# A change to a kernel

A Trainium2 kernel in raw Bass. Each change is traced through the code before it is run; then its result is given, and at the end why.

## The inputs

From the reference program:

~~~python
kernel_name = 'mk_perceiver_d2_seqx_r2_3526b6'
~~~

The reference program's inputs, by name, type and shape:

~~~text
x: float32 [1, 512, 512]
ctx_1024: float32 [1, 8192, 512]
L0_attn_W_in: float32 [2048, 512]
L0_attn_w_conv: float32 [1024, 4]
L0_attn_b_conv: float32 [1024]
L0_attn_W_x: float32 [1056, 1024]
L0_attn_W_dt: float32 [1024, 1024]
L0_attn_b_dt: float32 [1024]
L0_attn_A_log: float32 [1024, 16]
L0_attn_D: float32 [1024]
L0_attn_W_out: float32 [512, 1024]
L0_ffn_w1: float32 [2048, 512]
L0_ffn_conv_w: float32 [2048, 1, 3]
L0_ffn_conv_b: float32 [2048]
L0_ffn_w2: float32 [512, 2048]
L1_xattn_Wq: float32 [512, 512]
L1_xattn_Wkv: float32 [512, 1024]
L1_xattn_Wout: float32 [512, 512]
L1_xattn_gm: float32 [512]
L1_xattn_bm: float32 [512]
L1_xattn_gl: float32 [512]
L1_xattn_bl: float32 [512]
L1_attn_gamma: float32 [512]
L1_attn_w_qkv: float32 [512, 3072]
L1_attn_temperature: float32 [16, 1, 1]
L1_attn_w_out: float32 [1024, 512]
L1_ffn_router_w: float32 [8, 512]
L1_ffn_rg: float32 [8, 512, 2048]
L1_ffn_ru: float32 [8, 512, 2048]
L1_ffn_rd: float32 [8, 2048, 512]
L1_ffn_sg: float32 [512, 4096]
L1_ffn_su: float32 [512, 4096]
L1_ffn_sd: float32 [4096, 512]
~~~

## The kernel

This version passes the check below. Parts that the changes do not touch are left out, as marked.

~~~python
import concourse.bass as bass
import concourse.mybir as mybir
from contextlib import ExitStack
STOP = 6
F32 = mybir.dt.float32
F32R = mybir.dt.float32r
BF16 = mybir.dt.bfloat16
ACT = mybir.ActivationFunctionType
ALU = mybir.AluOpType
AX = mybir.AxisListType
P = 128
T = 512
D = 512
TT, DT = T // P, D // P
BANK = 512
LN_EPS = 1e-5
CTX = 8192
# ... lines 18 to 30 left out
NH, DK = 8, 64
PAIRS = NH // 2
KT = 4
KEYS = KT * P
KCHUNKS = CTX // KEYS + 1
# ... lines 36 to 52 left out
    def __init__(self, sem, base=0):
        self.sem, self.base = sem, base
# ... lines 55 to 57 left out
    def __init__(self, sems, units, per, before=None, evacuated=True, loads=True):
# ... lines 59 to 69 left out
    last = IB // 2 - 1
# ... lines 71 to 79 left out
class Map:
    def __init__(self, nc, start, end):
        self.nc, self.at, self.end = nc, start, end
    def __call__(self, name, shape, dtype=F32):
# ... lines 84 to 88 left out
        assert self.at <= self.end, (name, self.at, self.end)
# ... lines 90 to 93 left out
def build(nc, a, out):
    ctx = ExitStack()
    with ctx:
        def sem(name):
            return ctx.enter_context(nc.semaphore(name))
# ... lines 99 to 117 left out
        s1 = Map(nc, lasting.end, 229344)
# ... lines 119 to 126 left out
        base = lasting.end
# ... lines 128 to 208 left out
        pT_hi = s4("pT_hi", [P, KT, T], F32R)
        pT_lo = s4("pT_lo", [P, KT, T], F32R)
        wq_raw = Map(nc, at, s4.at)("wq_raw", [P, DT, D])
        at = s4.at
        rows4 = s4("rows4", [P, KT, D])
# ... lines 214 to 219 left out
        mv4 = s4("mv4", [P, KT, 2])
        rs4, ve4 = s4("rs4", [P, KT]), s4("ve4", [P, KT])
# ... lines 222 to 225 left out
        drop = s4("drop", [P, 2, TT])
# ... lines 227 to 278 left out
        before = s6("before", [P, P])
# ... lines 280 to 285 left out
        ps = ctx.enter_context(nc.psum_tensor("ps", [P, 8, BANK], F32))
# ... lines 287 to 290 left out
        pool_passed, dve_passed = sem("pool_passed"), sem("dve_passed")
# ... lines 292 to 309 left out
        dt_abs, dt_e, dt_l, dt_v, dt_ready = (sem(n) for n in ("dt_abs", "dt_e", "dt_l", "dt_v", "dt_ready"))
# ... lines 311 to 313 left out
        sc_decay, sc_drive, sc_scan, sc_read, sc_y = (sem(n) for n in ("sc_decay", "sc_drive", "sc_scan", "sc_read", "sc_y"))
        wo_loaded = [sem(f"wo_loaded{s}") for s in range(2)]
        wo_T, wo_hi, wo_lo = sem("wo_T"), sem("wo_hi"), sem("wo_lo")
# ... lines 317 to 333 left out
                    (sc_decay, IB * NS), (wo_hi, IB), (y_hi_ready, IB)],
            "dve": [(s1_chi, CHUNKS), (s1_cTlo, CHUNKS), (s1_ahi, CHUNKS), (conv_step, IB * TAPS), (dl_lo_ready, IB), (dt_v, IB),
                    (dt_ready, IB), (sc_scan, IB * NS), (sc_read, IB * SGS), (wo_lo, IB), (y_sum, IB), (y_gate, IB)],
            "pool": [(s1_clo, CHUNKS), (s1_alo, CHUNKS), (xc_hi_ready, IB), (xc_lo_ready, IB), (sc_drive, IB * SGS),
                     (y_lo_ready, IB), (pad_zero, 1)],
            "dma": [(w_loaded[w][c], 16) for w in range(2) for c in range(W_CHUNKS)],
        }
        def again(engine, *names):
            return [Signal(*retired[engine].pop(0)) for _ in names]
        (w4_q_loaded, w4_kv_loaded, w4_out_loaded, rows_loaded) = again("dma", "w4_q", "w4_kv", "w4_out", "rows")
        w4_loaded = [w4_q_loaded, w4_kv_loaded, w4_out_loaded]
        a4_T, q_mm, k_mm, v_mm, s4_sim, s4_pT, s4_pv, s4_oT, s4_out = again(
            "pe", "a4_T", "q_mm", "k_mm", "v_mm", "sim", "pT", "pv", "oT", "out")
        w4_hi, a4_hi, q_hi_ready, k_hi, v_hi, s4_exp, s4_alpha, s4_phi, s4_o = again(
# ... lines 348 to 356 stand in the diff
        retire("pe", (a4_T, KCHUNKS * DT), (q_mm, PAIRS), (k_mm, KCHUNKS * PAIRS), (v_mm, KCHUNKS * KT),
               (s4_sim, units4 * TT), (s4_pT, units4 * KT), (s4_pv, units4), (s4_oT, units4))
        retire("act", (w_rounded, 2 * W_CHUNKS), (xq_ready, TT), (wq_copied, 2 * HB), (xq_copied, DT), (scale_ready, 2),
# ... lines 360 to 366 stand in the diff
        w5_hi, x5_sq, p5_hi, p5_sq, t5_exp, s5_exp, a5_hi, o5_hi = again(
            "act", "w_hi", "x_sq", "p_hi", "p_sq", "t_exp", "exp", "a_hi", "o_hi")
        n5_sqrt = Signal(sem("n5_sqrt"))
        w5_lo, g5_ready, p5_lo, n5_read, s5_shift, s5_bd, a5_lo, o5_lo, s5_x = again(
            "dve", "w_lo", "gamma", "p_lo", "read", "shift", "bd", "a_lo", "o_lo", "x")
        x5_rn, n5_rs, bd_zero = again("pool", "rn", "rs", "zero")
        retire("pe", (p5_mm, UNITS), (n5_sum, 2 * XCB), (s5_sim, 2), (a5_T, 2), (o5_mm, XPAIRS), (s5_out, 1),
               (diag_sum, 2), (max_T, 1), (w_total, 1), (s3_out, 1), (s4_out, 1))
        retire("act", (w4_hi, 3), (a4_hi, KCHUNKS * DT), (q_hi_ready, 2 * NH), (k_hi, KCHUNKS * NH), (v_hi, KCHUNKS * KT),
               (s4_exp, units4 * TT), (s4_alpha, units4), (s4_phi, units4 * KT), (s4_o, units4))
        retire("dve", (w4_lo, 3), (rows_read, (KCHUNKS - 1) * KT), (rows_stats, (KCHUNKS - 1) * KT), (a4_aff, KCHUNKS * DT),
               (q_lo_ready, 2 * NH), (k_lo, KCHUNKS * NH), (v_lo, KCHUNKS * KT), (s4_chunkmax, units4 * TT), (s4_max, units4 * TT),
               (s4_plo, units4 * KT), (s4_halves, units4))
        retire("pool", (x5_rn, 2), (n5_rs, 1), (bd_zero, 1))
        retire("dma", (w4_q_loaded, 16), (w4_kv_loaded, 16), (w4_out_loaded, 16), (rows_loaded, 16 * (KCHUNKS - 1)),
               (bc_loaded, 64), (bc_stored, 16))
        rw_loaded, rgu_l0, rgu_l1, rd_l0, rd_l1, sh_l0, sh_l1 = again("dma", "rw", "rgu0", "rgu1", "rd0", "rd1", "sh0", "sh1")
        rgu_loaded, rd_loaded, sh_loaded = [rgu_l0, rgu_l1], [rd_l0, rd_l1], [sh_l0, sh_l1]
        rw_T, m_iota, m_logits, m_pos, m_xg, m_rT, r_mm, s_g, s_u, r_down, s_down, s6_out = again(
            "pe", "rw_T", "iota", "logits", "pos", "xg", "rT", "r_mm", "s_g", "s_u", "r_down", "s_down", "out")
        rw_hi, x6_sq, m_exp, m_xg_out, sh_hi, r_silu, s_silu, s_ahi, eo_done = again(
            "act", "rw_hi", "x_sq", "exp", "xg_out", "sh_hi", "r_silu", "s_silu", "s_ahi", "eo")
        rw_lo, m_shift, m_mask, m_disp, m_rT_out, sh_lo, r_mul, s_mul, s_alo, s6_x = again(
            "dve", "rw_lo", "shift", "mask", "disp", "rT_out", "sh_lo", "r_mul", "s_mul", "s_alo", "x")
        tri_made, x6_r, m_weighed = again("pool", "tri", "r", "weighed")
# ... lines 392 to 400 left out
        def _(sp):
# ... lines 402 to 472 left out
            sp.dma_start(rows4[:], key_rows[0]).then_inc(rows_loaded.sem, 16)
            with sp.Fori(1, KCHUNKS - 1) as g:
                sp.wait_ge(*a4_T((g + 1) * DT))
                sp.dma_start(rows4[:], key_rows[g]).then_inc(rows_loaded.sem, 16)
            sp.wait_ge(*a4_T(KCHUNKS * DT))
# ... lines 478 to 538 left out
        def _(pool):
# ... lines 540 to 554 left out
            def s1_front(q, m):
                n = q * ROUND + m
                pool.wait_ge(s1_chi, n + 1)
                nc.gpsimd.tensor_tensor(ctx_lo[:, m % 4], ctx_raw[:, m // GROUP % 2, m % GROUP],
                                        ctx_hi[:, m % 4].bitcast(F32), ALU.subtract).then_inc(s1_clo, 1)
            def s1_back(q, m):
                n = q * ROUND + m
                pool.wait_ge(s1_ahi, n + 1)
                nc.gpsimd.tensor_tensor(act_lo[:, m % 2], act[:, m % 2], act_hi[:, m % 2].bitcast(F32),
                                        ALU.subtract).then_inc(s1_alo, 1)
# ... lines 565 to 578 left out
            def split_conv(q, last):
                for k in range(2):
# ... lines 581 to 584 left out
                    pool.sem_inc(pool_passed, 1)
                    nc.gpsimd.tensor_tensor(xc_lo[:, ob], x_conv[:, ob], xc_hi[:, ob].bitcast(F32),
                                            ALU.subtract).then_inc(xc_lo_ready, 1)
# ... lines 588 to 590 left out
            def scan_pool(q, first, last):
                for b in range(2):
                    ib = q * 2 + b
                    for g in range(SGS):
                        n = ib * SGS + g
                        wait_from(pool, sc_scan, (n - 1) * SG)
                        pool.sem_inc(pool_passed, 1)
                        nc.gpsimd.tensor_tensor(drive[:, g % 2], x_conv[:, ib].unsqueeze(1).to_broadcast([P, SG, T]),
                                                b_all[:, g * SG:(g + 1) * SG], ALU.mult).then_inc(sc_drive, 1)
                        if g == 3 and not (first and b == 0):
                            split_rows(ib - 1)
            def split_rows(ib):
                pool.wait_ge(y_hi_ready, ib + 1)
                nc.gpsimd.tensor_tensor(y_lo[:], y_gated[:], y_hi[:].bitcast(F32), ALU.subtract).then_inc(y_lo_ready, 1)
# ... lines 605 to 607 left out
                return
            pool.wait_ge(s2_x, TT)
            nc.gpsimd.memset(pre_conv[:], 0.0).then_inc(edge_zero, 1)
            ln_scale(2)
            if STOP < 4:
                return
            ln_scale(3)
            nc.gpsimd.memset(neg_max[:], 3.0e38).then_inc(s4_init.sem, 1)
            nc.gpsimd.memset(total[:], 0.0).then_inc(s4_init.sem, 1)
            nc.gpsimd.memset(acc[:], 0.0).then_inc(s4_init.sem, 1)
            ln_scale(4)
            def affine_lo(c, dts=range(DT)):
                for dt in dts:
# ... lines 621 to 637 stand in the diff
                pool.wait_ge(*s4_halves(u + 1))
                pool.wait_ge(*s4_scaled((u + 1) * 3))
                nc.gpsimd.tensor_tensor(acc[:, h], acc[:, h], o_sum[:, h % 2], ALU.add).then_inc(s4_acc.sem, 1)
            def attend_pool(c, first, last):
                for h in range(NH):
                    u = c * NH + h
                    b = h % 2
                    pool.wait_ge(*s4_max((u + 1) * TT))
                    nc.gpsimd.tensor_tensor(drop[:, b], neg_new[:, b], neg_max[:, h], ALU.subtract).then_inc(s4_drop.sem, 1)
                    pool.wait_ge(*s4_drop(u + 1))
                    pool.sem_inc(pool_passed, 1)
                    nc.gpsimd.tensor_copy(neg_max[:, h], neg_new[:, b]).then_inc(s4_kept.sem, 1)
                    pool.wait_ge(*s4_alpha(u + 1))
                    if not first:
                        pool.wait_ge(*s4_acc(u - (NH - 1)))
                    nc.gpsimd.tensor_tensor(acc[:, h], acc[:, h], alpha[:, b].unsqueeze(2).to_broadcast([P, TT, DK]),
                                            ALU.mult).then_inc(s4_scaled.sem, 1)
                    nc.gpsimd.tensor_tensor(total[:, h], total[:, h], alpha[:, b], ALU.mult).then_inc(s4_scaled.sem, 1)
                    pool.wait_ge(*s4_scaled(u * 3 + 2))
                    nc.gpsimd.tensor_tensor(total[:, h], total[:, h], row_sum[:, b], ALU.add).then_inc(s4_scaled.sem, 1)
                    if not (first and h < 3):
# ... lines 659 to 665 stand in the diff
            with pool.Fori(1, KCHUNKS - 1) as c:
                attend_pool(c, False, False)
            attend_pool(KCHUNKS - 1, False, True)
            for h in range(NH - 3, NH):
                accumulate((KCHUNKS - 1) * NH + h, h)
            if STOP < 5:
                return
            pool.wait_ge(*s4_x(TT))
            nc.gpsimd.memset(attn_bd[:], 0.0).then_inc(bd_zero.sem, 1)
            ln_scale(5)
            pool.wait_ge(*x5_sq(TT))
            nc.gpsimd.tensor_scalar(sum_sq[:], sum_sq[:], TINY, None, ALU.max).then_inc(x5_rn.sem, 1)
            pool.wait_ge(*x5_rn(1))
# ... lines 679 to 700 left out
        def _(act_e):
            def ln_evacuate(r):
                for dt in range(DT):
                    act_e.wait_ge(xT_psum, DT * r + dt + 1)
                    nc.scalar.activation(xT_hi[:, dt], ps[:, dt], ACT.Copy).then_inc(xT_hi_ready, 1)
            ln_evacuate(0)
            def s1_front(q, m):
                n = q * ROUND + m
                act_e.wait_ge(s1_T, n + 1)
                nc.scalar.activation(ctxT_hi[:, m % 2], ps[:, m % 2], ACT.Copy).then_inc(s1_cThi, 1)
# ... lines 711 to 732 left out
            def weight_hi(st, n, m):
                act_e.wait_ge(*st.T(n + 1))
                nc.scalar.activation(wT_hi[:, m % 2], ps[:, m % 2], ACT.Copy).then_inc(st.hi.sem, 1)
            def x_turn(q, last):
                for k in range(2):
# ... lines 738 to 741 left out
                    nc.scalar.activation(x_in[:, n, TAPS - 1:], ps[:, 2 + k], ACT.Copy).then_inc(st_x.evac.sem, 1)
# ... lines 743 to 758 left out
            nc.scalar.activation(bc_rows[:], ps[:, 2], ACT.Copy).then_inc(st_bc.evac.sem, 1)
            def wx_turn(q, last):
                for m in range(4):
                    if not (last and m == 3):
                        weight_hi(st_wx, q * 4 + m + 1, m + 1)
                    if m % 2:
                        ob = q * 2 + m // 2
                        act_e.wait_ge(*st_wx.out(ob + 1))
                        nc.scalar.activation(dl_hi[:, ob], ps[:, 2 + m // 2], ACT.Copy).then_inc(dl_hi_ready, 1)
# ... lines 768 to 795 left out
            def scan_act(q, first, last):
                for b in range(2):
                    ib = q * 2 + b
                    for g in range(SGS):
# ... lines 800 to 804 left out
                        if g == 1:
                            act_e.wait_ge(wo_T, ib + 1)
                            nc.scalar.activation(wT_hi[:, b], ps[:, 2], ACT.Copy).then_inc(wo_hi, 1)
                        if g == 2 and not (first and b == 0):
                            rows_hi(ib - 1)
            def rows_hi(ib):
                act_e.wait_ge(y_gate, ib + 1)
                nc.scalar.activation(y_hi[:], y_gated[:], ACT.Copy).then_inc(y_hi_ready, 1)
# ... lines 813 to 819 left out
            for w in range(2):
                for c in range(W_CHUNKS):
                    act_e.wait_ge(w_shifted, w * W_CHUNKS + c + 1)
                    nc.scalar.activation(w_q[w][:, c], w_raw[w][:, c], ACT.Copy, bias=-MAGIC).then_inc(w_rounded, 1)
            for tt in range(TT):
                act_e.wait_ge(xq_shifted, tt + 1)
                nc.scalar.activation(xq[:, tt], xq_s[:, tt], ACT.Copy, bias=-MAGIC).then_inc(xq_ready, 1)
            for w in range(2):
                for hb in range(HB):
                    act_e.wait_ge(wq_T, w * HB + hb + 1)
                    to = w_qT[0][:, hb].rearrange("p a b -> p (a b)") if w == 0 else w_qT[1][:, hb]
                    nc.scalar.activation(to, ps_b[:, hb % 2, 0:D], ACT.Copy).then_inc(wq_copied, 1)
            for dt in range(DT):
                act_e.wait_ge(xq_T, dt + 1)
                nc.scalar.activation(xqT[:, dt], ps_b[:, 2 + dt % 2, 0:T], ACT.Copy).then_inc(xq_copied, 1)
            act_e.wait_ge(diag_sum, 1)
            nc.scalar.activation(scale_all[:], ps[:, 4], ACT.Copy).then_inc(scale_ready, 1)
# ... lines 837 to 844 left out
            nc.scalar.activation(scale_all[:], ps[:, 4], ACT.Copy).then_inc(scale_ready, 1)
            for c in range(4):
                act_e.wait_ge(hq_clipped, c + 1)
                part = hidden_s[:, c * 4:(c + 1) * 4]
                nc.scalar.activation(part, part, ACT.Copy, bias=MAGIC).then_inc(hq_shifted, 1)
            if STOP < 4:
                return
            for n, (hi, raw_) in enumerate(((wq_hi, wq_raw), (wkv_hi, wkv_raw))):
                act_e.wait_ge(*w4_loaded[n](16))
                nc.scalar.activation(hi[:], raw_[:], ACT.Copy).then_inc(w4_hi.sem, 1)
            def affine_hi(c, dts=range(DT)):
                for dt in dts:
                    act_e.wait_ge(*a4_aff(c * DT + (dt + 1)))
                    nc.scalar.activation(xT_hi[:, dt], affine[:, dt], ACT.Copy).then_inc(a4_hi.sem, 1)
# ... lines 859 to 862 left out
            def keys_hi(c):
                for h in range(NH):
                    own, other = halves(h)
                    act_e.wait_ge(*k_mm(c * PAIRS + (h // 2 + 1)))
                    nc.scalar.activation(keys_st[own, h], ps[own, 4 + h // 2 % 2], ACT.Copy).then_inc(k_hi.sem, 1)
            affine_hi(0)
            for h in range(NH):
                own, other = halves(h)
                act_e.wait_ge(*q_mm(h // 2 + 1))
                for to in (own, other):
                    nc.scalar.activation(q_hi[to, h], ps[own, 4 + h // 2 % 2], ACT.Copy, scale=SIM_SCALE).then_inc(q_hi_ready.sem, 1)
            keys_hi(0)
            def exps(u, b, qt, clear):
                act_e.wait_ge(*s4_max(u * TT + (qt + 1)))
                if qt == 0:
                    wait_from(act_e, s4_scaled, (u - 1) * 3)
                nc.scalar.activation(probs[:, b, qt], ps[:, qt], ACT.Exp, bias=neg_new[:, b, qt:qt + 1],
                                     accum_out=row_sum[:, b, qt:qt + 1]).then_inc(s4_exp.sem, 1)
            def alphas(u, b):
                act_e.wait_ge(*s4_drop(u + 1))
                nc.scalar.activation(alpha[:, b], drop[:, b], ACT.Exp).then_inc(s4_alpha.sem, 1)
            def take_output(u):
                act_e.wait_ge(*s4_pv(u + 1))
                nc.scalar.activation(o_part[:], ps[:, 6], ACT.Copy).then_inc(s4_o.sem, 1)
            def attend_act(c, first, last):
                if first:
                    for qt in range(TT):
                        exps(0, 0, qt, True)
                    alphas(0, 0)
                for h in range(NH):
                    u = c * NH + h
# ... lines 894 to 908 stand in the diff
                        for j in range(KT):
                            act_e.wait_ge(*v_mm(c * KT + (j + 1)))
                            nc.scalar.activation(values[:, j, :, 0:DK], ps[:, 4 + j % 2].rearrange("p (h d) -> p h d", h=NH),
                                                 ACT.Copy).then_inc(v_hi.sem, 1)
                    if last and h == 4:
                        act_e.wait_ge(*w4_loaded[2](16))
                        act_e.wait_ge(*v_mm(KCHUNKS * KT))
                        nc.scalar.activation(wout_hi[:], wout_raw[:], ACT.Copy).then_inc(w4_hi.sem, 1)
                    if h in (3, 4) and not last:
                        affine_hi(c + 1, (2 * h - 6, 2 * h - 5))
            attend_act(0, True, False)
            with act_e.Fori(1, KCHUNKS - 1) as c:
                attend_act(c, False, False)
            attend_act(KCHUNKS - 1, False, True)
            take_output(KCHUNKS * NH - 1)
# ... lines 924 to 928 left out
            def qkv_hi(c):
# ... lines 930 to 932 left out
                nc.scalar.activation(w5_hi_t[:, c % 2], w5_raw[:, c % 2], ACT.Copy).then_inc(w5_hi.sem, 1)
# ... lines 934 to 939 left out
            for dt in range(DT):
                act_e.wait_ge(xT_psum, 3 * DT + dt + 1)
                nc.scalar.activation(xT_hi[:, dt], ps[:, dt], ACT.Copy, scale=gamma5[:, dt:dt + 1]).then_inc(xT_hi_ready, 1)
            for c in range(3 * XCB):
                for j in range(4):
# ... lines 945 to 949 left out
                    if c < 2 * XCB:
# ... lines 951 to 956 left out
                        nc.scalar.activation(qk_hi[:, c // XCB, j, c % XCB * CB:(c % XCB + 1) * CB], ps[:, n % 4],
                                             ACT.Copy).then_inc(p5_hi.sem, 1)
                    else:
                        nc.scalar.activation(vT_hi[:, n - QK_UNITS], ps[:, n % 4], ACT.Copy).then_inc(p5_hi.sem, 1)
# ... lines 961 to 964 left out
            nc.scalar.activation(wo5_hi[:], wo5_raw[:], ACT.Copy).then_inc(w5_hi.sem, 1)
# ... lines 966 to 968 left out
            for b in range(2):
                act_e.wait_ge(*a5_T(b + 1))
                nc.scalar.activation(attnT_hi[:, b * 4:(b + 1) * 4], ps[:, 4 + b].rearrange("p (q d) -> p q d", d=P),
                                     ACT.Copy).then_inc(a5_hi.sem, 1)
            for p in range(XPAIRS):
                act_e.wait_ge(*o5_mm(p + 1))
                nc.scalar.activation(o5_hi_t[:, p], ps[:, p % 4], ACT.Copy).then_inc(o5_hi.sem, 1)
# ... lines 976 to 978 left out
            def shared_hi(e, j):
                act_e.wait_ge(*sh_loaded[j % 2]((e * 2 + (j // 2 + 1)) * 48))
                nc.scalar.activation(sh_hi_t[:, j % 2], sh_raw[:, j % 2], ACT.Copy).then_inc(sh_hi.sem, 1)
# ... lines 982 to 988 left out
            nc.scalar.activation(rwT_hi[:], ps[:, 4, 0:DT * NE], ACT.Copy).then_inc(rw_hi.sem, 1)
# ... lines 990 to 992 left out
            for n in range(2 * DT):
                act_e.wait_ge(*m_xg(n + 1))
                nc.scalar.activation(xgT[:, n // 2, n % 2 * 4:n % 2 * 4 + 4], ps[:, n % 4, 0:4 * CAP].rearrange("p (e c) -> p e c", c=CAP),
                                     ACT.Copy).then_inc(m_xg_out.sem, 1)
            act_e.wait_ge(*x6_sq(TT))
            def expert_act(e, first, last):
                for j in range(4):
# ... lines 1000 to 1009 left out
                    nc.scalar.activation(s_act_hi[:], s_act[:], ACT.Copy).then_inc(s_ahi.sem, 1)
                act_e.wait_ge(*r_down(e * 4 + 4))
                nc.scalar.activation(expert_out[0:CAP, e], ps[0:CAP, 3], ACT.Copy).then_inc(eo_done.sem, 1)
# ... lines 1013 to 1017 left out
        def _(dve):
            link = steps(dve_step)
            def ln_rows(r, rows=x_res):
# ... lines 1021 to 1024 left out
                for tt in range(TT):
                    nc.vector.tensor_scalar(xn[:, tt], rows[:, tt], ln_mv[:, tt, 0:1], ln_rstd[:, tt:tt + 1],
                                            ALU.subtract, ALU.mult).then_inc(xn_ready, 1)
            def ln_low(r):
                for dt in range(DT):
                    dve.wait_ge(xT_hi_ready, DT * r + dt + 1)
                    nc.vector.tensor_tensor(xT_lo[:, dt], ps[:, dt], xT_hi[:, dt].bitcast(F32),
                                            ALU.subtract).then_inc(xT_lo_ready, 1)
# ... lines 1033 to 1035 left out
            def s1_front(q, m):
# ... lines 1037 to 1042 left out
                nc.vector.tensor_tensor(ctxT_lo[:, m % 2], ps[:, m % 2], ctxT_hi[:, m % 2].bitcast(F32),
                                        ALU.subtract).then_inc(s1_cTlo, 1)
# ... lines 1045 to 1071 left out
            def weight_lo(st, n, m):
                dve.wait_ge(*st.hi(n + 1))
                nc.vector.tensor_tensor(wT_lo[:, m % 2], ps[:, m % 2], wT_hi[:, m % 2].bitcast(F32),
                                        ALU.subtract).then_inc(st.lo.sem, 1)
# ... lines 1076 to 1097 left out
            def wx_turn(q, last):
                for m in range(4):
                    if not (last and m == 3):
                        weight_lo(st_wx, q * 4 + m + 1, m + 1)
                    if m % 2:
                        ob = q * 2 + m // 2
                        dve.wait_ge(dl_hi_ready, ob + 1)
                        nc.vector.tensor_tensor(dl_lo[:, ob], ps[:, 2 + m // 2], dl_hi[:, ob].bitcast(F32),
                                                ALU.subtract).then_inc(dl_lo_ready, 1)
# ... lines 1107 to 1123 left out
            def scan_dve(q, first, last):
                for b in range(2):
# ... lines 1126 to 1132 left out
                    for g in range(SGS):
# ... lines 1134 to 1142 left out
                        if g == 1 and not (first and b == 0):
                            gate_rows(ib - 1, 1 - b)
                        if g == 2:
                            dve.wait_ge(wo_hi, ib + 1)
                            nc.vector.tensor_tensor(wT_lo[:, b], ps[:, 2], wT_hi[:, b].bitcast(F32), ALU.subtract).then_inc(wo_lo, 1)
# ... lines 1148 to 1191 left out
            for w in range(2):
                for c in range(W_CHUNKS):
                    n = w * W_CHUNKS + c
                    part = w_raw[w][:, c]
                    nc.vector.tensor_scalar(part, part, w_scale[:, w:w + 1], 1.0, ALU.mult, ALU.min).then_inc(w_clipped, 1)
                    dve.wait_ge(w_clipped, n + 1)
                    nc.vector.tensor_scalar(part, part, -1.0, MAGIC, ALU.max, ALU.add).then_inc(w_shifted, 1)
# ... lines 1199 to 1203 left out
            def conv_turn(q, last, first=False):
                for k in range(2):
                    hb = q * 2 + k
                    dve.wait_ge(h_product, hb + 1)
                    if not first:
# ... lines 1209 to 1218 left out
            conv_turn(0, False, first=True)
# ... lines 1220 to 1230 left out
            for c in range(4):
                part = hidden_s[:, c * 4:(c + 1) * 4]
                nc.vector.tensor_tensor(part, hidden[:, c * 4:(c + 1) * 4], scale_all[:].unsqueeze(1).to_broadcast([P, 4, T]),
                                        ALU.mult).then_inc(hq_scaled, 1)
                dve.wait_ge(hq_scaled, c + 1)
                nc.vector.tensor_scalar(part, part, -128.0, 127.0, ALU.max, ALU.min).then_inc(hq_clipped, 1)
            for c in range(4):
                dve.wait_ge(hq_shifted, c + 1)
                nc.vector.tensor_scalar(hidden_q[:, c * 4:(c + 1) * 4], hidden_s[:, c * 4:(c + 1) * 4], MAGIC, None,
                                        ALU.subtract).then_inc(hq_ready, 1)
# ... lines 1241 to 1250 left out
            for n, (hi, lo, raw_) in enumerate(((wq_hi, wq_lo, wq_raw), (wkv_hi, wkv_lo, wkv_raw))):
                dve.wait_ge(*w4_hi(n + 1))
                nc.vector.tensor_tensor(lo[:], raw_[:], hi[:].bitcast(F32), ALU.subtract).then_inc(w4_lo.sem, 1)
            def affine_rows(c, g, b, dts=range(DT)):
                for dt in dts:
                    dve.wait_ge(*a4_T(c * DT + (dt + 1)))
                    wait_from(dve, a4_lo, c * DT + (dt + 1 - DT))
                    nc.vector.tensor_scalar(affine[:, dt], ps[:, 4 + dt % 2], g[:, dt:dt + 1], b[:, dt:dt + 1],
                                            ALU.mult, ALU.add).then_inc(a4_aff.sem, 1)
# ... lines 1260 to 1263 left out
            def keys_lo(c):
                for h in range(NH):
                    own, other = halves(h)
                    dve.wait_ge(*k_hi(c * NH + (h + 1)))
                    nc.vector.tensor_tensor(keys_st[other, h], ps[own, 4 + h // 2 % 2], keys_st[own, h].bitcast(F32),
                                            ALU.subtract).then_inc(k_lo.sem, 1)
            affine_rows(0, g_lat, b_lat)
            for h in range(NH):
                own, other = halves(h)
                dve.wait_ge(*q_hi_ready(2 * h + 2))
                for to in (own, other):
                    nc.vector.scalar_tensor_tensor(q_lo[to, h], ps[own, 4 + h // 2 % 2], SIM_SCALE, q_hi[own, h].bitcast(F32),
                                                   ALU.mult, ALU.subtract).then_inc(q_lo_ready.sem, 1)
            keys_lo(0)
            dve.wait_ge(*s4_init(3))
            def maxima(u, h, qt):
                b = h % 2
                dve.wait_ge(*s4_sim(u * TT + (qt + 1)))
                if qt == 0:
                    wait_from(dve, s4_kept, u - 1)
                nc.vector.tensor_reduce(neg_chunk[:, b, qt:qt + 1], ps[:, qt], AX.X, ALU.max, negate=True).then_inc(s4_chunkmax.sem, 1)
                dve.wait_ge(*s4_chunkmax(u * TT + (qt + 1)))
                nc.vector.tensor_tensor(neg_new[:, b, qt:qt + 1], neg_chunk[:, b, qt:qt + 1], neg_max[:, h, qt:qt + 1],
                                        ALU.min).then_inc(s4_max.sem, 1)
            def add_halves(u, h):
                dve.wait_ge(*s4_oT(u + 1))
                wait_from(dve, s4_acc, u - 1)
                nc.vector.tensor_reduce(o_sum[:, h % 2], ps[:, 7].rearrange("p (t x d) -> p t d x", x=2, d=DK), AX.X,
                                        ALU.add).then_inc(s4_halves.sem, 1)
            def attend_dve(c, first, last):
                if first:
                    for qt in range(TT):
                        maxima(0, 0, qt)
                for h in range(NH):
# ... lines 1298 to 1312 stand in the diff
                    if h == 0 and not last:
                        dve.wait_ge(*rows_loaded((c + 1) * 16))
                        for j in range(KT):
                            nc.vector.bn_stats(st4[:, j], rows4[:, j]).then_inc(rows_read.sem, 1)
                            dve.wait_ge(*rows_read(c * KT + (j + 1)))
                            dve.sem_inc(dve_passed, 1)
                            nc.vector.bn_aggr(mv4[:, j], st4[:, j]).then_inc(rows_stats.sem, 1)
                    if h == 0:
                        for j in range(KT):
# ... lines 1322 to 1334 stand in the diff
            for tt in range(TT):
                nc.vector.tensor_tensor(xn[:, tt].rearrange("p (h d) -> p h d", h=NH), acc[:, :, tt],
                                        total[:, :, tt].unsqueeze(2).to_broadcast([P, NH, DK]), ALU.mult).then_inc(xn_ready, 1)
            ln_low(2)
            dve.wait_ge(*s4_out(1))
            for tt in range(TT):
                nc.vector.tensor_tensor(x_res[:, tt], ps[:, 4 + tt], x_res[:, tt], ALU.add).then_inc(s4_x.sem, 1)
            if STOP < 5:
                return
            dve.wait_ge(*s4_x(TT))
            ln_rows(5)
            def qkv_lo(c):
                dve.wait_ge(*w5_hi(c + 1))
                nc.vector.tensor_tensor(w5_lo_t[:, c % 2], w5_raw[:, c % 2], w5_hi_t[:, c % 2].bitcast(F32),
                                        ALU.subtract).then_inc(w5_lo.sem, 1)
# ... lines 1350 to 1355 left out
            for dt in range(DT):
                dve.wait_ge(xT_hi_ready, 3 * DT + dt + 1)
                nc.vector.scalar_tensor_tensor(xT_lo[:, dt], ps[:, dt], gamma5[:, dt:dt + 1], xT_hi[:, dt].bitcast(F32),
                                               ALU.mult, ALU.subtract).then_inc(xT_lo_ready, 1)
# ... lines 1360 to 1365 left out
            def soften():
# ... lines 1367 to 1383 left out
                nc.vector.tensor_tensor(sim5[:], sim5[:], m5[:].unsqueeze(2).to_broadcast(spread_), ALU.subtract).then_inc(s5_shift.sem, 1)
# ... lines 1385 to 1393 left out
            for c in range(3 * XCB):
                for j in range(4):
# ... lines 1396 to 1403 left out
                    nc.vector.tensor_tensor(to, ps[:, n % 4], of.bitcast(F32), ALU.subtract).then_inc(p5_lo.sem, 1)
# ... lines 1405 to 1408 left out
            nc.vector.tensor_tensor(wo5_lo[:], wo5_raw[:], wo5_hi[:].bitcast(F32), ALU.subtract).then_inc(w5_lo.sem, 1)
            attend_matrix()
            for b in range(2):
                dve.wait_ge(*a5_hi(b + 1))
                nc.vector.tensor_tensor(attnT_lo[:, b * 4:(b + 1) * 4], ps[:, 4 + b].rearrange("p (q d) -> p q d", d=P),
                                        attnT_hi[:, b * 4:(b + 1) * 4].bitcast(F32), ALU.subtract).then_inc(a5_lo.sem, 1)
            for p in range(XPAIRS):
                dve.wait_ge(*o5_hi(p + 1))
                nc.vector.tensor_tensor(o5_lo_t[:, p], ps[:, p % 4], o5_hi_t[:, p].bitcast(F32), ALU.subtract).then_inc(o5_lo.sem, 1)
# ... lines 1418 to 1426 left out
            nc.vector.tensor_tensor(rwT_lo[:], ps[:, 4, 0:DT * NE], rwT_hi[:].bitcast(F32), ALU.subtract).then_inc(rw_lo.sem, 1)
            def shared_lo(n, j):
                dve.wait_ge(*sh_hi(n + 1))
                nc.vector.tensor_tensor(sh_lo_t[:, j % 2], sh_raw[:, j % 2], sh_hi_t[:, j % 2].bitcast(F32),
                                        ALU.subtract).then_inc(sh_lo.sem, 1)
# ... lines 1432 to 1440 left out
            nc.vector.tensor_tensor(logits[:], logits[:], c6[:].unsqueeze(2).to_broadcast(all_), ALU.subtract).then_inc(m_shift.sem, 1)
# ... lines 1442 to 1469 left out
            def expert_dve(e, first, last):
                for j in range(4):
# ... lines 1472 to 1482 left out
                    nc.vector.tensor_tensor(s_act_lo[:], s_act[:], s_act_hi[:].bitcast(F32), ALU.subtract).then_inc(s_alo.sem, 1)
# ... lines 1484 to 1491 left out
        def _(pe):
# ... lines 1493 to 1521 left out
            def s1_down(q, m, first=False, final=False):
# ... lines 1523 to 1526 left out
                for tt in range(TT):
                    t = slice(tt * P, (tt + 1) * P)
                    last = product(ps[:, 4 + tt], (act_hi[:, m % 2, t], act_lo[:, m % 2, t]),
                                   (ctx_hi[:, m % 4], ctx_lo[:, m % 4]), first, final)
# ... lines 1531 to 1536 left out
            s1_down(0, 0, first=True)
# ... lines 1538 to 1552 left out
            def unit_transpose(st, q, m, src):
                pe.wait_ge(*st.loaded[m % 2]((q * (st.turn // 2) + (m // 2 + 1)) * 16))
                for kt in range(4):
                    last = nc.tensor.transpose(ps[:, m % 2, kt * P:(kt + 1) * P], src[:, m % 2, kt * P:(kt + 1) * P], ident[:])
                last.then_inc(st.T.sem, 1)
            def unit_product(st, q, m, moving):
# ... lines 1559 to 1562 left out
                for kt in range(4):
                    last = product(ps[:, 2 + b], (wT_hi[:, m % 2, kt], wT_lo[:, m % 2, kt]),
                                   (moving[0][:, 4 * h + kt], moving[1][:, 4 * h + kt]),
                                   h == 0 and kt == 0, h == st.per - 1 and kt == 3)
# ... lines 1567 to 1593 left out
            def scan_pe(q, first, last):
                for b in range(2):
# ... lines 1596 to 1598 left out
                    for kt in range(4):
                        done = nc.tensor.transpose(ps[:, 2, kt * P:(kt + 1) * P], raw[:, b, kt * P:(kt + 1) * P], ident[:])
                    done.then_inc(wo_T, 1)
                    for g in range(SGS):
# ... lines 1603 to 1607 left out
                        if g == 3 and not (first and b == 0):
                            project_rows(ib - 1, 1 - b, first and b == 1, False)
# ... lines 1610 to 1647 left out
            def h_turn(q, last, first=False):
                for k in range(2):
                    hb = q * 2 + k
                    if not first:
# ... lines 1652 to 1655 left out
            h_turn(0, False, first=True)
# ... lines 1657 to 1665 left out
            def out_block(hb, first, last):
                for tt in range(TT):
                    done = nc.tensor.matmul(ps[:, 4 + tt], hidden_q[:, hb, tt * P:(tt + 1) * P], w_qT[1][:, hb],
                                            start=first, stop=last)
# ... lines 1670 to 1676 left out
            def rows_transpose(rows, c, dts=range(DT)):
                for dt in dts:
                    if dt >= 2:
                        pe.wait_ge(*a4_aff(c * DT + (dt - 1)))
# ... lines 1681 to 1685 left out
            pe.wait_ge(*a4_lo(DT))
# ... lines 1687 to 1697 left out
            def project_keys(c, u=None):
                pe.wait_ge(*a4_lo((c + 1) * DT))
                for hp in range(PAIRS):
                    if hp >= 2:
                        pe.wait_ge(*k_lo(c * NH + 2 * (hp - 1)))
                    elif u is not None:
                        pe.wait_ge(*s4_plo(u * KT + (hp - 1)))
                    cols = slice(hp * P, (hp + 1) * P)
                    for dt in range(DT):
                        done = product(ps[:, 4 + hp % 2], (wkv_hi[:, dt, cols], wkv_lo[:, dt, cols]),
                                       (xT_hi[:, dt], xT_lo[:, dt]), dt == 0, dt == DT - 1)
                    done.then_inc(k_mm.sem, 1)
            def project_values(c, u):
                for j in range(KT):
                    if j >= 2:
                        pe.wait_ge(*v_lo(c * KT + (j - 1)))
                    else:
                        pe.wait_ge(*s4_plo(u * KT + (j + 3)))
                    keys = slice(j * P, (j + 1) * P)
                    for dt in range(DT):
# ... lines 1718 to 1726 stand in the diff
                    nc.tensor.matmul(ps[:, qt], q_hi[:, h, q], keys_st[:, h], start=True, stop=False)
                    nc.tensor.matmul(ps[:, qt], q_lo[:, h, q], keys_st[:, h], start=False, stop=True).then_inc(s4_sim.sem, 1)
            def probs_transpose(u, h, kt):
                for qt in range(TT):
                    if kt == 0:
                        pe.wait_ge(*s4_exp(u * TT + (qt + 1)))
                    done = nc.tensor.transpose(ps[:, 4 + kt % 2, qt * P:(qt + 1) * P], probs[:, h % 2, qt, kt * P:(kt + 1) * P], ident[:])
                done.then_inc(s4_pT.sem, 1)
            def weigh_values(u, h, kt):
                pe.wait_ge(*s4_plo(u * KT + (kt + 1)))
                nc.tensor.matmul(ps[:, 6], values[:, kt, h], pT_hi[:, kt], start=kt == 0, stop=False)
                done = nc.tensor.matmul(ps[:, 6], values[:, kt, h], pT_lo[:, kt], start=False, stop=kt == KT - 1)
                if kt == KT - 1:
                    done.then_inc(s4_pv.sem, 1)
            def output_transpose(u):
                pe.wait_ge(*s4_o(u + 1))
                wait_from(pe, s4_halves, u)
                for qt in range(TT):
                    done = nc.tensor.transpose(ps[:, 7, qt * P:(qt + 1) * P], o_part[:, qt * P:(qt + 1) * P], ident[:])
                done.then_inc(s4_oT.sem, 1)
            def attend_pe(c, first, last):
                for h in range(NH):
# ... lines 1749 to 1770 stand in the diff
                    if before_:
# ... lines 1772 to 1781 stand in the diff
            similarities(0, 0, 0, True)
            pe.wait_ge(*k_lo(NH))
            attend_pe(0, True, False)
            with pe.Fori(1, KCHUNKS - 1) as c:
                attend_pe(c, False, False)
            attend_pe(KCHUNKS - 1, False, True)
            weigh_values(KCHUNKS * NH - 1, NH - 1, 2)
            weigh_values(KCHUNKS * NH - 1, NH - 1, 3)
            output_transpose(KCHUNKS * NH - 1)
            ln_transpose(5, 2)
            pe.wait_ge(xT_lo_ready, 3 * DT)
            pe.wait_ge(*w4_lo(3))
            for tt in range(TT):
# ... lines 1795 to 1826 left out
            for c in range(3 * XCB):
                pe.wait_ge(*w5_lo(c + 1))
                for j in range(4):
# ... lines 1830 to 1832 left out
                    part = slice(j * P, (j + 1) * P)
                    for dt in range(DT):
                        x_, w_ = (xT_hi, xT_lo), (w5_hi_t[:, c % 2], w5_lo_t[:, c % 2])
                        if c < 2 * XCB:
                            done = product(ps[:, n % 4], [half[:, dt, part] for half in x_], [half[:, dt] for half in w_], dt == 0, dt == DT - 1)
                        else:
                            done = product(ps[:, n % 4], [half[:, dt, part] for half in w_], [half[:, dt] for half in x_], dt == 0, dt == DT - 1)
# ... lines 1840 to 1928 left out
            def expert_pe(e, first, last):
                for j in range(4):
# ... lines 1931 to 1943 left out
                    for tt in range(TT):
                        t = slice(tt * P, (tt + 1) * P)
                        done = product(ps[:, 4 + tt], (s_act_hi[:, t], s_act_lo[:, t]), (sh_hi_t[:, s, 2], sh_lo_t[:, s, 2]),
                                       first and j == 0, False)
# ... lines 1948 to 1971 left out
~~~

## The check

Each version is built for the chip and then run in the instruction-level simulator with its race detector on. The run must end, and the outputs must be finite and agree with the reference within bounds. A version can fail by a data race, a semaphore race, a deadlock, NaN or inf, wrong values, a read of memory that it has not written, or a refusal by the build. The simulator fills memory that was never written with NaN and refuses most reads of bytes that still belong to an earlier tile.

## Change 1, to the kernel above

~~~diff
--- before.py
+++ after.py
@@ -348,9 +348,10 @@
             "act", "w4_hi", "a4_hi", "q_hi", "k_hi", "v_hi", "exp", "alpha", "phi", "o")
         (w4_lo, rows_read, rows_stats, a4_aff, q_lo_ready, k_lo, v_lo, s4_chunkmax, s4_max, s4_plo, s4_halves, s4_x) = again(
             "dve", "w4_lo", "read", "stats", "aff", "q_lo", "k_lo", "v_lo", "chunkmax", "max", "plo", "halves", "x")
-        s4_init, rows_scaled, rows_normal, a4_lo, s4_drop, s4_kept, s4_scaled = again(
-            "pool", "init", "scaled", "normal", "a4_lo", "drop", "kept", "s4_scaled")
+        s4_init, rows_scaled, a4_lo, s4_drop, s4_kept, s4_scaled = again(
+            "pool", "init", "scaled", "a4_lo", "drop", "kept", "s4_scaled")
         s4_acc = Signal(sem("s4_acc"))
+        rows_normal = sem("rows_normal")
         def retire(engine, *counts):
             retired[engine] += [(sig.sem, sig.base + n) if isinstance(sig, Signal) else (sig, n) for sig, n in counts]
         units4 = KCHUNKS * NH
@@ -360,7 +361,7 @@
                (h_silu, HB), (hq_shifted, 4))
         retire("dve", (w_shifted, 2 * W_CHUNKS), (xq_shifted, TT), (h_scaled, HB), (h_conv, 3 * HB), (hq_scaled, 4),
                (hq_clipped, 4), (hq_ready, 4), (diag_ready, 2), (w_clipped, 2 * W_CHUNKS), (s3_x, TT))
-        retire("pool", (s4_init, 3), (rows_scaled, 2 * (KCHUNKS - 1)), (rows_normal, (KCHUNKS - 1) * KT), (a4_lo, KCHUNKS * DT))
+        retire("pool", (s4_init, 3), (rows_scaled, 2 * (KCHUNKS - 1)), (a4_lo, KCHUNKS * DT))
         w5_loaded0, w5_loaded1, wo5_loaded = again("dma", "w5_0", "w5_1", "wo5")
         w5_loaded = [w5_loaded0, w5_loaded1]
         p5_mm, n5_sum, s5_sim, a5_T, o5_mm, s5_out = again("pe", "mm", "sum", "sim", "aT", "o", "out")
@@ -621,17 +622,12 @@
                     pool.wait_ge(*a4_hi(c * DT + (dt + 1)))
                     nc.gpsimd.tensor_tensor(xT_lo[:, dt], affine[:, dt], xT_hi[:, dt].bitcast(F32),
                                             ALU.subtract).then_inc(a4_lo.sem, 1)
-            def normalize_rows(c):
+            def scale_rows(c):
                 pool.wait_ge(*rows_stats(c * KT))
                 pool.sem_inc(pool_passed, 1)
                 nc.gpsimd.tensor_scalar(ve4[:], mv4[:, :, 1], LN_EPS, None, ALU.add).then_inc(rows_scaled.sem, 1)
                 pool.wait_ge(*rows_scaled(c * 2 - 1))
                 nc.gpsimd.tensor_tensor(rs4[:], ve4[:], neg_half[:, 0:KT], ALU.pow).then_inc(rows_scaled.sem, 1)
-                pool.wait_ge(*rows_scaled(c * 2))
-                pool.sem_inc(pool_passed, 1)
-                for j in range(KT):
-                    nc.gpsimd.tensor_scalar(rows4[:, j], rows4[:, j], mv4[:, j, 0:1], rs4[:, j:j + 1],
-                                            ALU.subtract, ALU.mult).then_inc(rows_normal.sem, 1)
             affine_lo(0)
             pool.wait_ge(*s4_init(3))
             def accumulate(u, h):
@@ -659,7 +655,7 @@
                         accumulate(u - 3, (h - 3) % NH)
                     if not last:
                         if h == 0:
-                            normalize_rows(c + 1)
+                            scale_rows(c + 1)
                         if h in (4, 5):
                             affine_lo(c + 1, (2 * h - 8, 2 * h - 7))
             attend_pool(0, True, False)
@@ -894,15 +890,13 @@
                     end = last and h == NH - 1
                     if h == NH - 1 and not last:
                         keys_hi(c + 1)
-                    for part in range(2):
-                        for kt in (2 * part, 2 * part + 1):
-                            if not end:
-                                exps(u + 1, (h + 1) % 2, kt, False)
-                        for kt in (2 * part, 2 * part + 1):
-                            act_e.wait_ge(*s4_pT(u * KT + (kt + 1)))
-                            nc.scalar.activation(pT_hi[:, kt], ps[:, 4 + kt % 2], ACT.Copy).then_inc(s4_phi.sem, 1)
-                        if part == 0 and not (first and h == 0):
+                    for k in range(KT):
+                        if not end:
+                            exps(u + 1, (h + 1) % 2, k, False)
+                        if k == 1 and not (first and h == 0):
                             take_output(u - 1)
+                        act_e.wait_ge(*s4_pT(u * KT + (k + 1)))
+                        nc.scalar.activation(pT_hi[:, k], ps[:, 4 + k % 2], ACT.Copy).then_inc(s4_phi.sem, 1)
                     if not end:
                         alphas(u + 1, (h + 1) % 2)
                     if h == 0:
@@ -1298,15 +1292,14 @@
                     u = c * NH + h
                     if h == NH - 1 and not last:
                         keys_lo(c + 1)
-                    if not (last and h == NH - 1):
-                        for qt in range(TT):
-                            maxima(u + 1, (h + 1) % NH, qt)
-                    for kt in range(KT):
-                        dve.wait_ge(*s4_phi(u * KT + (kt + 1)))
-                        nc.vector.tensor_tensor(pT_lo[:, kt], ps[:, 4 + kt % 2], pT_hi[:, kt].bitcast(F32),
+                    for k in range(KT):
+                        if not (last and h == NH - 1):
+                            maxima(u + 1, (h + 1) % NH, k)
+                        dve.wait_ge(*s4_phi(u * KT + (k + 1)))
+                        nc.vector.tensor_tensor(pT_lo[:, k], ps[:, 4 + k % 2], pT_hi[:, k].bitcast(F32),
                                                 ALU.subtract).then_inc(s4_plo.sem, 1)
-                        if kt == 1 and not (first and h < 2):
-                            add_halves(u - 2, (h - 2) % NH)
+                    if not (first and h == 0):
+                        add_halves(u - 1, (h - 1) % NH)
                     if last and h == 4:
                         dve.wait_ge(*w4_hi(3))
                         nc.vector.tensor_tensor(wout_lo[:], wout_raw[:], wout_hi[:].bitcast(F32), ALU.subtract).then_inc(w4_lo.sem, 1)
@@ -1322,13 +1315,18 @@
                             dve.wait_ge(*v_hi(c * KT + (j + 1)))
                             nc.vector.tensor_tensor(values[:, j, :, DK:2 * DK], ps[:, 4 + j % 2].rearrange("p (h d) -> p h d", h=NH),
                                                     values[:, j, :, 0:DK].bitcast(F32), ALU.subtract).then_inc(v_lo.sem, 1)
+                    if not last and h == 1:
+                        dve.wait_ge(*rows_scaled((c + 1) * 2))
+                        dve.sem_inc(dve_passed, 1)
+                        for j in range(KT):
+                            nc.vector.tensor_scalar(rows4[:, j], rows4[:, j], mv4[:, j, 0:1], rs4[:, j:j + 1],
+                                                    ALU.subtract, ALU.mult).then_inc(rows_normal, 1)
                     if not last and h in (3, 4):
                         affine_rows(c + 1, g_ctx, b_ctx, (2 * h - 6, 2 * h - 5))
             attend_dve(0, True, False)
             with dve.Fori(1, KCHUNKS - 1) as c:
                 attend_dve(c, False, False)
             attend_dve(KCHUNKS - 1, False, True)
-            add_halves(KCHUNKS * NH - 2, NH - 2)
             add_halves(KCHUNKS * NH - 1, NH - 1)
             dve.wait_ge(*s4_acc(KCHUNKS * NH))
             link(dve, nc.vector.reciprocal(total[:], total[:]))
@@ -1718,9 +1716,9 @@
                         done = product(ps[:, 4 + j % 2], (xT_hi[:, dt, keys], xT_lo[:, dt, keys]),
                                        (wkv_hi[:, dt, D:2 * D], wkv_lo[:, dt, D:2 * D]), dt == 0, dt == DT - 1)
                     done.then_inc(v_mm.sem, 1)
-            def similarities(u, c, h, first):
+            def similarities(u, c, h, first, qts=range(TT)):
                 pe.wait_ge(*k_lo(c * NH + (h + 1)))
-                for qt in range(TT):
+                for qt in qts:
                     if not first:
                         pe.wait_ge(*s4_exp(u * TT + (qt + 1 - TT)))
                     q = slice(qt * P, (qt + 1) * P)
@@ -1749,22 +1747,26 @@
                     u, before_ = c * NH + h, not (first and h == 0)
                     if h == NH - 1 and not last:
                         project_keys(c + 1, u)
-                    if h < NH - 1:
-                        similarities(u + 1, c, h + 1, False)
-                    elif not last:
-                        similarities(u + 1, c + 1, 0, False)
-                        pe.wait_ge(*k_lo((c + 1) * NH + NH))
                     if h == 1:
                         pe.wait_ge(*v_lo(c * KT + KT))
-                    if h in (4, 5) and not last:
-                        pe.wait_ge(*a4_aff((c + 1) * DT + (2 * h - 6)))
-                    for kt in range(KT):
-                        if kt >= 2 or before_:
-                            pe.wait_ge(*s4_plo(u * KT + (kt - 1)))
-                        probs_transpose(u, h, kt)
-                        if kt == 1 and before_:
+                    for k in range(KT):
+                        if h < NH - 1:
+                            similarities(u + 1, c, h + 1, False, (k,))
+                        elif not last:
+                            similarities(u + 1, c + 1, 0, False, (k,))
+                        if k == 0 and before_:
                             weigh_values(u - 1, (h - 1) % NH, 2)
                             weigh_values(u - 1, (h - 1) % NH, 3)
+                        if k == 0:
+                            if h == NH - 1 and not last:
+                                pe.wait_ge(*k_lo((c + 1) * NH + NH))
+                            if h in (4, 5) and not last:
+                                pe.wait_ge(*a4_aff((c + 1) * DT + (2 * h - 6)))
+                        if k == 3 and before_:
+                            output_transpose(u - 1)
+                        if k >= 2 or before_:
+                            pe.wait_ge(*s4_plo(u * KT + (k - 1)))
+                        probs_transpose(u, h, k)
                     if h == 0:
                         project_values(c, u)
                         pe.wait_ge(*v_lo(c * KT + 2))
@@ -1772,10 +1774,8 @@
                         pe.wait_ge(*s4_o(u))
                     weigh_values(u, h, 0)
                     weigh_values(u, h, 1)
-                    if before_:
-                        output_transpose(u - 1)
                     if not last and h in (3, 4):
-                        pe.wait_ge(*rows_normal((c + 1) * KT))
+                        pe.wait_ge(rows_normal, (c + 1) * KT)
                         pe.wait_ge(*s4_plo(u * KT + KT))
                         rows_transpose(rows4, c + 1, (2 * h - 6, 2 * h - 5))
             project_keys(0)
~~~

### Trace

1. The diff, in order.
 - `again("pool")` takes six names instead of seven; `rows_normal` becomes a fresh semaphore, and the pool retire list loses it.
 - Pool: `normalize_rows` becomes `scale_rows`, losing its `rows_scaled(c * 2)` wait and its writes of `rows4`.
 - ACT: `exps` and `pT_hi` copies alternate per `k`; `take_output` moves before copy 1.
 - DVE: `maxima` and `pT_lo` alternate; `add_halves` lags one unit and follows the loop; `rows4` is normalised at h==1; one tail call goes.
 - PE: `similarities` takes `qts`; sims (banks 0-3) and transposes (banks 4, 5) alternate; the bank 6 and bank 7 work moves; `rows_normal` is waited on raw.

2. Pool semaphores. The list holds seven: s1_clo, s1_alo, xc_hi, xc_lo, sc_drive, y_lo, pad_zero. Six are taken in order, so `a4_lo` now sits on xc_hi_ready and `s4_scaled` on y_lo_ready, each with its base from the tuple. `pad_zero` remains; the retire call appends s4_init, rows_scaled, a4_lo. `x5_rn, n5_rs, bd_zero` take pad_zero (base 1), s4_init and rows_scaled. `rows_scaled` ends at 2*16 = 32, which is the retired count. Then a4_lo plus the three x5 entries feed the next three names, so no pop meets an empty list. Earlier waits on pad_zero lie in left-out lines of stages 1 to 2, long before stage 5. One extra semaphore is allocated; the Trainium skill gives 256 per core, and the total in use cannot be formed.

3. `rows_normal` counts from 0, 4 per chunk: 4 after c=0, 36 after c=8, 64 after c=15. PE waits `(c + 1) * KT`, namely 4, 36, 64. These match, and only DVE increments it.

4. Who writes the operands of the moved normalise? `rows4` comes by DMA, and DVE waited `rows_loaded((c+1)*16)` at h==0. `mv4` comes from `bn_aggr`; Pool waits `rows_stats((c+1)*KT)` before reading it, and DVE waits `rows_scaled((c+1)*2)`, so that wait covers both `rs4` and `mv4` by completion. That matters because the skill page on the Vector engine warns that its drain does not make a same-engine read-after-write safe. The operands are F32 in SBUF with two `[P,1]` scalars of one dtype, legal on DVE.

5. Could the next chunk overwrite these while still read? `rows4` is reloaded after `a4_T((g+1)*DT)`; those transposes waited `rows_normal`. The next `bn_aggr` follows `rows_loaded`, hence the same chain, and the next `rs4` write follows `rows_stats`. Ordered.

6. PE banks 0-3. `similarities(u+1,...,(k,))` waits `s4_exp(u*TT + k + 1)`. That exp waited `s4_max(u*TT+k+1)`, which follows the `neg_chunk` read of the bank on DVE. Both readers of bank k are done.

7. Banks 4 and 5. `probs_transpose(u,h,k)` waits `s4_plo(u*KT + k - 1)`: k=0 needs the previous unit's kt=2 (bank 4), k=1 its kt=3 (bank 5), k=2 this unit's kt=0. At u=0, k=0 and 1 have no such wait, but `k_lo(NH)` precedes. At h==1 `v_lo(c*KT+KT)` precedes the loop; at h==7 `k_lo((c+1)*NH+NH)` and at h 4, 5 `a4_aff` stand before transpose 0. What runs ahead of those waits touches only bank 0 and bank 6.

8. Single buffers `pT_hi`, `pT_lo`: is unit u-1 still being read? `weigh_values(u-1,2)` and `(3)` come at k==0 ahead of transpose 0, and 0 and 1 at the end of unit u-1. The ACT write waits `s4_pT(u*KT+1)`; the skill page on TensorE says matmuls complete in program order. `probs[(u+1)%2]` was last read by transpose 3 of u-1, for which ACT waited in unit u-1. Closed.

9. Bank 6 and `o_part`. `take_output(u-1)` waits `s4_pv(u)`, given at PE k==0. `output_transpose(u-2)`, the older reader of `o_part`, was issued at k==3 of unit u-1, earlier on PE. `weigh_values(u,h,0)` waits `s4_o(u)` before bank 6 is restarted.

10. Bank 7 and `o_sum`. `output_transpose(u-1)` waits `s4_halves >= u-1`, so `add_halves(u-2)` is done. `add_halves(u-1)` waits `s4_acc >= u-2`, that is, accumulate(u-3), the last reader of that half. Counts: units 1 to 135 give 135, plus the tail for 135 itself, in all 136 = KCHUNKS*NH; the dropped tail call would have been a duplicate.

11. Deadlock in a middle unit? PE k=0: sim 0, weigh 2 and 3 (needing plo of u-1), transpose 0. DVE k=0: max 0 then plo 0; ACT k=0: exp 0 then phi 0. PE k=1: sim 1, transpose 1. ACT k=1: exp 1, `take_output`, whose pv came at PE k=0. PE k=2 needs plo 0, available. PE k=3 needs `s4_o(u)` from ACT k=1 and halves from DVE's end of u-1, both earlier. DVE's `add_halves(u-1)` follows plo 3, after PE k=3 issued the transpose. No return edge.

12. Pool's part. Pool unit u needs max of u, alpha of u (ACT's end of u-1), and `s4_halves(u-2)` from DVE's end of u-2. DVE's end of u needs acc u-2, made in Pool unit u before `scale_rows`. At h==0, DVE reaches `bn_stats` without ACT's alpha of u+1, so Pool's `rows_stats` wait is met; Pool then gives drop u+1, ACT its alpha and `v_hi`, DVE `v_lo`, and PE its h==1 wait. DVE's h==1 wait on `rows_scaled` needs only Pool's h==0. At h==3 PE's row transposes need plo 4 and `rows_normal`, and DVE's affine follows `a4_T`. No cycle.

13. Ends and statistics. In the last unit sims, maxima and exps are all skipped together. `neg_new` of u+1 overwrites u-1's: Pool's read is covered by `s4_kept` at u, and ACT's bias read by the sim's exp wait. `row_sum` is covered by `s4_scaled(u*3)`.

14. Weighing: no step found a fault. The riskiest new access is DVE's in-place write of `rows4` with `rs4` and `mv4`, closed by `dve.wait_ge(*rows_scaled((c + 1) * 2))` before and `pe.wait_ge(rows_normal, (c + 1) * KT)` after. The remaining doubt is the total of semaphores and left-out lines. The forecast is that the version passes.

Verdict before the run: it passes the check (chance of passing: 87 in 100).

### Result

The version passed the check.

## Why change 1 passed

A near version failed with a data race:

~~~text
RaceCondition: Single-core race (core 0)
WRITE(values_138) without proper synchronization with prior op READ(values_138) which is PE instruction #3364, but this WRITE is only synchronized with PE instructions through #3345.
Prior Instruction I-9246 :  PE Matmult wait:S[wo_lo]>=11 out=[dt.float32@ps_set+3072:[[4096, 128], [1, 512]]] in=[dt.float32r@pT_hi_143_set+1024:[[2048, 128], [1, 512]], dt.float32r@values_138_set+2048:[[4096, 128], [1, 128]]] start_tensor_calc=False stop_tensor_calc=False tile_size=(128, 128) tile_position=(0, 0) 
[cut]
~~~

From that version to this one:

~~~diff
--- before.py
+++ after.py
@@ -1748,4 +1748,6 @@
                     if h == NH - 1 and not last:
                         project_keys(c + 1, u)
+                    if h == 1:
+                        pe.wait_ge(*v_lo(c * KT + KT))
                     for k in range(KT):
                         if h < NH - 1:
@@ -1759,6 +1761,4 @@
                             if h == NH - 1 and not last:
                                 pe.wait_ge(*k_lo((c + 1) * NH + NH))
-                            if h == 1:
-                                pe.wait_ge(*v_lo(c * KT + KT))
                             if h in (4, 5) and not last:
                                 pe.wait_ge(*a4_aff((c + 1) * DT + (2 * h - 6)))
~~~

The dangerous part is moving `weigh_values(u - 1, (h - 1) % NH, 2)` and `3` up to `k == 0`. At h==1 they read `values[:, kt, 0]` for kt 2 and 3 of the chunk just projected. After `project_values(c, u)` at h==0, PE waits only `v_lo(c * KT + 2)`, which covers j 0 and 1. The line `pe.wait_ge(*v_lo(c * KT + KT))`, standing before `for k in range(KT)`, covers j 2 and 3 before the reads. In the passing kernel the same wait stood ahead of those calls, which came at `kt == 1`.

The near version put that wait after the two calls. Its message names a PE read of `pT_hi` at +1024 and `values` at +2048. With T = 512 per kt of `pT_hi` and NH × 2·DK = 1024 elements per kt of `values`, both are kt 2, h 0. The wait on `wo_lo`, the semaphore that `s4_plo` takes over, is what `weigh_values` carries. The writer is not named; likely it is ACT's `v_hi` copy or DVE's `v_lo` subtraction for j 2, synchronised only with the projection matmuls before the read. The rule comes from the message: a write must be ordered with an earlier read by another engine.

On a chip. No chip run of this version is shown, and a pass in the simulator leaves that open.

The trace in hindsight. The forecast held, but the decisive access was not closed. Step 7 quotes the saving line, "At h==1 `v_lo(c*KT+KT)` precedes the loop", only for banks 4 and 5. Step 8 follows `pT_hi` and `pT_lo` through the moved `weigh_values` calls and omits their third operand, `values`. Step 14 named `rows4` as the riskiest access, where the near run points to `values`. The last sentence of step 7 is too broad: at h==7 `project_keys(c + 1, u)` runs ahead of the `k_lo` wait and writes banks 4 and 5, under its own waits on `s4_plo` and `k_lo`. Step 2 rested on left-out lines for `pad_zero` and for the semaphore total; the pass settles both for the check.

To carry over. When a matmul is moved earlier on PE, list every operand it reads, and check that the wait covering each operand's last written slice still stands ahead of it, even if that wait also guards a PSUM bank.
